# A change to a kernel

A Trainium2 kernel in raw Bass. Each change is traced through the code before it is run; then its result is given, and at the end why.

## The inputs

From the reference program:

~~~python
kernel_name = 'mk_recurrent_d2_jaxref_r8_03f8a8'
~~~

The reference program's inputs, by name, type and shape:

~~~text
L0_attn_x: float32 [8, 512, 128]
L0_attn_Wz: float32 [128, 128]
L0_attn_bz: float32 [128]
L0_attn_Wx: float32 [128, 128]
L0_attn_bx: float32 [128]
L0_attn_WB: float32 [128, 16]
L0_attn_bB: float32 [16]
L0_attn_WC: float32 [128, 16]
L0_attn_bC: float32 [16]
L0_attn_Wdt: float32 [128, 128]
L0_attn_bdt: float32 [128]
L0_attn_A_log: float32 [128, 16]
L0_attn_Wout: float32 [128, 128]
L0_attn_bout: float32 [128]
L0_ffn_router_w: float32 [8, 128]
L0_ffn_w1_w: float32 [8, 512, 128]
L0_ffn_w1_b: float32 [8, 512]
L0_ffn_w2_w: float32 [8, 128, 512]
L0_ffn_w2_b: float32 [8, 128]
L0_ffn_wg_w: float32 [8, 512, 128]
L0_ffn_wg_b: float32 [8, 512]
L1_attn_WQ: float32 [128, 128]
L1_attn_WK: float32 [128, 128]
L1_attn_WV: float32 [128, 128]
L1_ffn_w_ln1: float32 [128]
L1_ffn_Wq: float32 [128, 1024]
L1_ffn_Wkva: float32 [128, 48]
L1_ffn_Wkvb: float32 [16, 512]
L1_ffn_Wo: float32 [1024, 128]
L1_ffn_w_ln2: float32 [128]
L1_ffn_Wgate: float32 [128, 8]
L1_ffn_expert_bias: float32 [8]
L1_ffn_Wg: float32 [8, 128, 64]
L1_ffn_Wu: float32 [8, 128, 64]
L1_ffn_Wd: float32 [8, 64, 128]
L1_ffn_sWg: float32 [1, 128, 64]
L1_ffn_sWu: float32 [1, 128, 64]
L1_ffn_sWd: float32 [1, 64, 128]
~~~

## The kernel

This version passes the check below. Parts that the changes do not touch are left out, as marked.

~~~python
from contextlib import ExitStack
import numpy as np
import concourse.bass as bass
from concourse import mybir
ALU = mybir.AluOpType
ACT = mybir.ActivationFunctionType
AX = mybir.AxisListType.X
F32 = mybir.dt.float32
BF16 = mybir.dt.bfloat16
F32R = mybir.dt.float32r
U32 = mybir.dt.uint32
P = 128
B, L = 8, 512
J = L // P
NS = 16
E, FF = 8, 512
# ... lines 17 to 25 left out
ROWS = 2 * P
# ... lines 27 to 32 left out
WEIGHTS = [
    ("ident", [P, P]), ("sel_bc", [96, 32]), ("mask", [P, P]), ("mask_t", [P, P]), ("cos", [P, L]), ("sin", [P, L]),
    ("one_row", [P, 1]), ("lower", [P, E * E]), ("sel_den", [P, 4]), ("sel_comb", [3 * E, MT * P]),
    ("wz", [P, P]), ("wx", [P, P]), ("wdt", [P, P]), ("wbc", [P, 96]), ("a_log", [P, NS]), ("wout", [P, P]),
    ("bz", [P, 1]), ("bx", [P, 1]), ("bdt", [P, 1]), ("bbc", [96, 1]), ("bout", [P, P]),
    ("router0", [P, E]), ("wexp", [P, E * XW]), ("bexp", [P, E * XB // P]),
    ("before", [P, P]), ("ones", [P, P]), ("steps", [P, T]), ("tiles", [P, NT]),
# ... lines 40 to 45 left out
SETUP_ONLY = {"mask", "mask_t", "wq", "wk", "wq_nope_t", "wkvb_t", "wo_nope", "a_log", "bz", "wq1", "wk1"}
LAYER0_ONLY = {"before", "ones", "steps", "tiles", "router0"}
# ... lines 48 to 51 left out
COUNTS = ("before", "ones", "steps", "tiles")
SCAN_PARTS = ("wdt", "wbc", "bdt", "bbc", "wx", "wz", "bx", "bz", "a_log", "wout", "bout")
OTHERS = ("wq_nope_t", "wkvb_t", "wo_nope", "mask", "mask_t", "wq", "wk", "lower", "wq1", "wk1")
KQ = KD - 1
PER = 2
NC = NS // PER
def two_layers(nc, x, w, out, xs, ys):
    with ExitStack() as ctx:
        def sb(name, shape, dt=F32):
            return ctx.enter_context(nc.sbuf_tensor(name, shape, dt))
        def sems(names, scope=ctx):
            return [scope.enter_context(nc.semaphore(n)) for n in names.split()]
# ... lines 64 to 68 left out
        c = {name: sb("c_" + name, shape) for name, shape in WEIGHTS
             if name not in SETUP_ONLY | LAYER0_ONLY | DRAM_ONLY}
        bank = [ctx.enter_context(nc.psum_tensor(f"bank{i}", [P, 2, L], F32)) for i in range(4)]
        def bk(i):
# ... lines 73 to 79 stand in the diff
        eps = sb("eps", [P, 1])
        wvo = sb("wvo", [P, 4, P])
        vaug = sb("vaug", [P, 2, J, 32])
# ... lines 83 to 87 left out
        scan = scan_tiles(nc, ctx)
# ... lines 89 to 92 left out
        bc_d = nc.dram_tensor("scan_bc", (B, 2 * NS, L), F32, kind="Internal").ap()
        rec_d = nc.dram_tensor("head_recips", (B * 4, P, 16), F32, kind="Internal").ap()
        gate_d = nc.dram_tensor("gates_turned", (B, E, L), F32, kind="Internal").ap()
# ... lines 96 to 111 left out
        scan_of = Scan(nc, scan, c, scan_s, rows_in, bc_d, neg_a, half_bz)
# ... lines 113 to 116 left out
        layer1(nc, sems_of_stage, bk, bank, c, x, ys, out, locals())
# ... lines 118 to 128 left out
SCAN_SEMS = ("sc_dtp sc_bcp sc_zp sc_xp sc_dtr sc_bc sc_bc_out sc_exp sc_parts sc_z sc_dt sc_u sc_a sc_ub sc_scan sc_hc sc_add sc_sum sc_yz "
             "sc_outp sc_rows sc_x")
def scan_tiles(nc, ctx):
    def sb(name, shape, dt=F32):
# ... lines 133 to 139 stand in the diff
    return t.rearrange("p a b -> p (a b)")
class Scan:
    def __init__(self, nc, v, c, s, rows_in, bc_d, neg_a, half_bz):
        self.nc, self.v, self.c, self.s, self.rows_in = nc, v, c, s, rows_in
        self.bc_d, self.neg_a, self.half_bz = bc_d, neg_a, half_bz
    def project(self, what, to, xn_t):
        s, c = self.s, self.c
        weight, rows, sem = {"dt": (c["wdt"][:], P, "sc_dtp"), "bc": (c["wbc"][:, 0:2 * NS], 2 * NS, "sc_bcp"),
                             "x": (c["wx"][:], P, "sc_xp"), "z": (c["wz"][:], P, "sc_zp")}[what]
        self.nc.tensor.matmul(to[0:rows, :], weight, xn_t, start=True, stop=True).then_inc(s[sem], 1)
    def project_out(self, pe, b, to):
        pe.wait_ge(self.s["sc_yz"], b + 1)
        for j in range(J):
            last = self.nc.tensor.matmul(to[:, j * P:(j + 1) * P], self.v["z"][:, j * P:(j + 1) * P], self.c["wout"][:],
                                         start=True, stop=True)
# ... lines 155 to 161 stand in the diff
            eng.wait_ge(self.s["sc_bc_out"], 16 * (b + 1))
        if n >= 2:
            eng.wait_ge(self.s["sc_ub" if what == 0 else "sc_hc"], n - 1)
        first = NS * what + PER * k
        eng.dma_start(self.v["bc_wide"][:, n % 2, what, :, :],
                      self.bc_d[b, first:first + PER, :].partition_broadcast(P)).then_inc(self.rows_in[what][n % 2], 16)
    def take_bc(self, act, b, at):
# ... lines 169 to 175 stand in the diff
        act.wait_ge(s["sc_dtp"], b + 1)
        if b >= 1:
            act.wait_ge(s["sc_dt"], b)
# ... lines 179 to 190 left out
    def decay(self, act, b, k):
# ... lines 192 to 196 left out
        for j in range(PER):
            state = PER * k + j
# ... lines 199 to 212 left out
    def take_x(self, act, b, at):
# ... lines 214 to 216 left out
        self.nc.scalar.activation(self.v["xn_t"][:], at, ACT.Identity, bias=self.c["bx"][:]).then_inc(self.s["sc_x"], 1)
# ... lines 218 to 241 left out
    def weigh(self, dve, b, k):
        n, s, v = b * NC + k, self.s, self.v
        dve.wait_ge(s["sc_scan"], n + 1)
        if k == 0 and b >= 1:
            dve.wait_ge(s["sc_yz"], b)
        dve.wait_ge(self.rows_in[1][n % 2], 16 * (n // 2 + 1))
        to = v["ub"] if k >= 1 else v["y"]
        self.nc.vector.tensor_tensor(to[:], v["state"][:], v["bc_wide"][:, n % 2, 1, :, :], ALU.mult).then_inc(s["sc_hc"], 1)
# ... lines 250 to 264 left out
        self.nc.vector.scalar_tensor_tensor(self.v["rows"][:, b % 3, :, :], at.rearrange("p (j d) -> p j d", j=J), 0.5,
                                            self.c["bout"][:].unsqueeze(1).to_broadcast([P, J, P]),
                                            ALU.mult, ALU.add).then_inc(self.s["sc_rows"], 1)
def route(nc, sems_of_stage, bk, c, x, xs, t):
# ... lines 269 to 272 left out
    with ExitStack() as own:
        def sb(name, shape, dt=F32):
            return own.enter_context(nc.sbuf_tensor(name, shape, dt))
# ... lines 276 to 290 left out
        slot = sb("slot", [P, T, E])
# ... lines 292 to 311 left out
        scan = t["scan_of"]
        x_v = x.rearrange("b (j p) d -> b p j d", p=P)
        with nc.Block() as block:
            @block.sync
            def _(sp):
# ... lines 317 to 369 left out
                for low in (0, 64):
                    for table, name, half in ((t["cos_q"], "cos", even), (t["sin_q"], "sin", odd)):
                        rows = w[name][half, :].unsqueeze(1).to_broadcast([16, 4, L])
                        sp.dma_start(table[low:low + 64, :], rows).then_inc(t["late_in"], 16)
# ... lines 374 to 378 left out
            def _(pe):
                mm = nc.tensor.matmul
# ... lines 381 to 400 left out
                mm(bk(5)[:, P:P + 1], c["before"][:], c["ones"][:, 0:1], start=True, stop=True).then_inc(s["counted_psum"], 1)
# ... lines 402 to 412 left out
                mm(bk(2)[:, 2 * P:3 * P], c["wq1"][:], c["wk1"][:], start=True, stop=True).then_inc(s["both_psum"], 1)
# ... lines 414 to 439 left out
            def _(act):
# ... lines 441 to 465 left out
                latent = bk(1)[:, 0:H * LAT].rearrange("p (t pp par f) -> p t par pp f", t=2, pp=4, par=2)
                for tile in range(2):
                    for par in range(2):
                        last = af(wq_kind[:, 2, tile, 64 * par:64 * par + 64].rearrange("p (f pp) -> p pp f", pp=4),
                                  latent[:, tile, par, :, :], ACT.Copy)
# ... lines 471 to 488 left out
            def _(pool):
                link = chain_of(pool, s["pool_chain"])
                g_ = nc.gpsimd
                g_.memset(eps[:], EPS).then_inc(s["eps_ready"], 1)
                g_.memset(t["minus_half"][:], -0.5)
                g_.memset(t["scan"]["a"][:, :, :, 0:1], 0.0)
                g_.memset(t["ones16"][:], 1.0)
                g_.memset(wvo[:], 0.0).then_inc(s["blank_ready"], 1)
                link(g_.memset(wk_kind[:], 0.0))
                link(g_.memset(vaug[:], 0.0))
                g_.memset(vaug[:, :, :, LAT:LAT + 1], 1.0).then_inc(s["blank_ready"], 1)
                pool.wait_ge(s["scan_in"], 16 * len(SCAN_PARTS))
                g_.tensor_scalar(t["half_bz"][:], c["bz"][:], 0.5, None, ALU.mult).then_inc(s["half_ready"], 1)
                pool.wait_ge(s["biases_in"], 32)
                split = chain_of(pool, s["biases_split"])
                split(g_.memset(t["bias16"][:], 0.0))
                split(g_.tensor_copy(bias_part[:, 0, :], b2[:]))
                split(g_.tensor_tensor(bias_rest[:, 0, :], b2[:], bias_part[:, 0, :], ALU.subtract))
                split(g_.tensor_copy(bias_part[:, 1, :], bias_rest[:, 0, :]))
                split(g_.tensor_tensor(bias_rest[:, 1, :], bias_rest[:, 0, :], bias_part[:, 1, :], ALU.subtract))
                split(g_.tensor_copy(bias_part[:, 2, :], bias_rest[:, 1, :]))
                pool.wait_ge(s["others_in"], 16 * len(OTHERS))
# ... lines 511 to 517 stand in the diff
                        for par in range(2):
                            g_.tensor_copy(wq_kind[:, kind, tile, 64 * par:64 * par + 64].rearrange("p (f pp) -> p pp f", pp=4),
                                           wq[:, tile, par, :, kind:ROPE:2])
                wk = c["wk"][:].rearrange("p (par f) -> p par f", par=2)
                wk_of = wk_kind[:].rearrange("p k (par f) -> p k par f", par=2)
                g_.tensor_copy(wk_of[:, 0, :, 0:16], wk[:, :, 0:ROPE:2])
                g_.tensor_copy(wk_of[:, 0, :, 16:32], wk[:, :, 1:ROPE:2])
                g_.tensor_copy(wk_of[:, 0, :, 32:48], wk[:, :, 32:48])
                g_.tensor_copy(wk_of[:, 1, :, 0:16], wk[:, :, 1:ROPE:2])
                g_.tensor_copy(wk_of[:, 1, :, 16:32], wk[:, :, 0:ROPE:2])
                pool.wait_ge(s["decay_ready"], 1)
                link(g_.tensor_scalar(neg_a[:], neg_a[:], -1.0, None, ALU.mult))
            @block.vector
            def _(dve):
# ... lines 532 to 562 left out
                for k in range(2):
                    best = t["gate2"][:, k, 0:T].unsqueeze(2)
                    link(v.tensor_reduce(best, among[:], AX, ALU.max))
                    link(v.tensor_tensor(firsts[:, k, :, :], among[:], best.to_broadcast([P, T, E]), ALU.is_ge))
# ... lines 567 to 626 left out
def experts0(nc, sems_of_stage, bk, c, xs, ys, t):
    w2, bias16, ones16, expert_of, wexp, bias_cols = t["w2"], t["bias16"], t["ones16"], t["expert_of"], t["w"]["wexp"], t["bias_cols"]
    xn_t_all, scan = t["xn_t_all"], t["scan_of"]
    taken = []
    with ExitStack() as own:
        def sb(name, shape, dt=F32):
            return own.enter_context(nc.sbuf_tensor(name, shape, dt))
# ... lines 634 to 656 left out
        with nc.Block() as block:
            @block.sync
            def _(sp):
# ... lines 660 to 665 left out
                def put(lo, hi):
                    sp.wait_ge(s["yrow_ready"], hi)
                    rows = ys[lo * ROWS:hi * ROWS]
                    sp.dma_start(rows.rearrange("(m p) d -> p m d", p=P), yrow[:, 2 * lo:2 * hi, :]).then_inc(s["y_out"], 16)
# ... lines 670 to 682 left out
            def _(pe):
                mm = nc.tensor.matmul
# ... lines 685 to 754 left out
            def _(act):
# ... lines 756 to 809 left out
            def _(pool):
# ... lines 811 to 826 left out
            def _(dve):
                v = nc.vector
                for m in range(SCAN_TILE, NT + 2):
# ... lines 830 to 850 left out
                    if (at := chunk_due(m - 2)) is not None:
                        scan.weigh(dve, *at)
# ... lines 853 to 879 left out
SLOTS = 24
# ... lines 881 to 891 left out
             z=(2, 5), gate=(32, None), out=(33, 7)),
    2: dict(fetch=(-28, None), bc=(-23, 6), store=(-22, None), dt=(-6, 5), log=(-5, None), make_dt=(-4, None), x=(-1, 6),
            z=(1, 6), gate=(32, None), out=(33, 6)),
# ... lines 895 to 901 stand in the diff
def layer1(nc, sems_of_stage, bk, bank, c, x, ys, out, t):
    vaug, wvo, scan, cos_k, sin_k, cos_q, sin_q = (t[k] for k in "vaug wvo scan_of cos_k sin_k cos_q sin_q".split())
    wq_kind, wk_kind, rec_d, gate_d, xnt_d = (t[k] for k in "wq_kind wk_kind rec_d gate_d xnt_d".split())
    xn_ts = t["scan"]["xn_t"]
    taken = []
    with ExitStack() as own:
        def sb(name, shape, dt=F32):
            return own.enter_context(nc.sbuf_tensor(name, shape, dt))
# ... lines 910 to 921 left out
        kk = sb("kk", [P, 2, L])
        kr = sb("kr", [P, 2, L], F32R)
        turned = sb("turned", [P, 2, L])
        cmp_a, cmp_b = (turned[:, i, 0:J * E * E].rearrange("p (j a b) -> p j a b", j=J, a=E) for i in range(2))
# ... lines 926 to 935 stand in the diff
        work_a, work_b = sb("work_a", [P, L]), sb("work_b", [P, L])
        v1 = sb("v1", [P, J, P])
        neg_max1, den1, rden1 = sb("neg_max1", [P, J]), sb("den1", [P, J]), sb("rden1", [P, J])
# ... lines 939 to 945 left out
        xm, xm_t, ffn = work_a, work_b, work_a
        def rows_of(tile):
            return tile[:].rearrange("p (j d) -> p j d", j=J)
# ... lines 949 to 955 stand in the diff
        s = dict(zip(names.split(), sems_of_stage(" ".join("l1_" + n for n in names.split()), own, taken)))
        max_in = sems_of_stage("l1_max_in0 l1_max_in1", own, taken)
        q_in = sems_of_stage("l1_q_in0 l1_q_in1", own, taken)
        rows_gathered = t["rows_gathered"]
        first_rows = sems_of_stage(" ".join(f"l1_first_rows{j}" for j in range(J)), own, taken)
        key_groups = (((0, 0),), ((1, 0), (3, 3 * P)), ((2, 0),))
        KG = len(key_groups)
        query_groups = (((3, 0),), ((2, 0), (0, 3 * P)), ((1, 0),))
        def due(slot, what):
            b, rest = divmod(slot - WHEN[what], SLOTS)
            return b if rest == 0 and 0 <= b < B else None
        def late(slot, what, by=3):
# ... lines 968 to 975 left out
        def query_rows(eng, b, tile, kind):
# ... lines 977 to 981 left out
            if m >= 3 and kind == 0:
                eng.wait_ge(s["st_psum"], 12 * (m - 2))
            for par in range(2):
                low = 64 * par + 16 * kind
                eng.dma_start(q_all[low:low + 16, m % 3, :, :].bitcast(F32),
                             query_rows_of[tile][64 * par:64 * par + 64, kind, :]).then_inc(q_in[tile], 16)
        def scan_start(b):
            return SCAN_START + SCAN_STRIDE * NC * (b - SCANNED)
        def scan_due(slot, what):
            for b in range(SCANNED, B):
                after, bank_of = SCAN_PIECES[scan_start(b) % SLOTS][what]
                if slot == scan_start(b) + after:
                    return b, bank_of
        def chunk_due(slot, after):
            n, rest = divmod(slot - after - SCAN_START, SCAN_STRIDE)
            return (SCANNED + n // NC, n % NC) if rest == 0 and 0 <= n < (B - SCANNED) * NC else None
        def quad_due(slot, after):
            quad, rest = divmod(slot - after, 6)
            return quad if rest == 0 and 0 <= quad < 4 * B else None
        QUADS, SLOT0, SLOT1 = 4 * B, -SLOTS - 6, SLOTS * B + SLOTS + 2
        with nc.Block() as block:
            @block.sync
            def _(sp):
# ... lines 1005 to 1011 left out
                    sp.dma_start(xn_ts[:, :], xnt_d[b]).then_inc(s["xts_in"], 16)
                def maximum_rows(quad):
                    sp.wait_ge(s["nmt_ready"], quad + 1)
# ... lines 1015 to 1021 stand in the diff
                        sp.wait_ge(s["recip_ready"], quad)
                    sp.dma_start(dens[:, :], o[LAT:P:32, quad % HEADS_KEPT, :]).then_inc(s["dens_in"], 16)
                def spread_reciprocals(quad):
                    sp.wait_ge(s["recip_ready"], quad + 1)
                    sp.dma_start(rec_d[quad], recs[:, :]).then_inc(s["rec_out"], 16)
                def take_reciprocals(quad):
                    sp.wait_ge(s["rec_out"], 16 * (quad + 1))
                    if quad >= 1:
                        sp.wait_ge(s["yn_ready"], quad)
                    row = rec_d[quad].rearrange("(h a) w -> h (a w)", h=4)
                    sp.dma_start(rec_wide[:, :], row.unsqueeze(1).to_broadcast([4, 32, L])).then_inc(s["rec_in"], 16)
                def spread_gates(b):
                    sp.wait_ge(s["gates_t_ready"], b + 1)
                    if b < B - 1:
                        rows = gate_d[b].rearrange("e (j w) -> j e w", j=J)
                        sp.dma_start(rows, gates_rows).then_inc(s["gates_out"], 16)
                    else:
                        sp.dma_start(gate_d[b], gates_t).then_inc(s["gates_out"], 16)
# ... lines 1040 to 1049 left out
                for slot in range(SLOT0, SLOT1):
                    if (b := due(slot, "fetch")) is not None and b >= 1:
                        fetch_x(b)
                    if (quad := quad_due(slot, DENS)) is not None and quad < QUADS - 1:
                        denominators(quad)
                    if (quad := quad_due(slot, SPREAD)) is not None and quad < QUADS - 1:
                        spread_reciprocals(quad)
                    if (quad := quad_due(slot, SPREAD + 1)) is not None and quad < QUADS - 1:
# ... lines 1058 to 1083 left out
            def _(pe):
                mm = nc.tensor.matmul
# ... lines 1086 to 1093 left out
                def keep_clock(to, n):
                    for _ in range(n):
                        mm(to[:, 0:L], t["ident16"][:], t["mask16"][:].unsqueeze(1).to_broadcast([P, J, P]), start=True, stop=True)
                def scores(slot):
                    quad, r = divmod(slot, 6)
                    kg, pr = divmod(r, 2)
                    b, pair = quad // 4, 2 * (quad % 2) + pr
                    if r == 0:
                        pe.wait_ge(max_in[quad % 2], 16 * (quad // 2 + 1))
                        if quad % 4 == 0:
                            pe.wait_ge(s["kk_ready"], b + 1)
                    if slot >= 1:
                        pe.wait_ge(s["p_ready"], slot)
                    for kt, at in key_groups[kg]:
# ... lines 1108 to 1129 stand in the diff
                        if quad % 4 == 0:
                            pe.wait_ge(s["vaug_ready"], b + 1)
                    for kt, at in key_groups[kg]:
                        for pr in range(2):
                            for par in range(2):
                                row = 32 * (2 * pr + par)
                                last = mm(bk(4)[row:row + 32, kt * P:L], vaug[:, b % 2, kt, :],
                                          probs[:, (6 * quad + 2 * kg + pr) % RING, par, at:at + L - kt * P],
                                          start=(kt == 0), stop=(kg == KG - 1))
                    last.then_inc(s["av_done"], 1)
                def maxima(quad, j):
                    pr, g = divmod(j, KG)
                    b, pair = quad // 4, 2 * (quad % 2) + pr
# ... lines 1143 to 1147 left out
                    if 6 * quad + j >= 1:
                        pe.wait_ge(s["max_used"], 6 * quad + j)
                    for i, at in query_groups[g]:
                        n = (i + 1) * P
                        for par in range(2):
                            rows = slice(64 * par, 64 * par + KQ)
                            mm(bank[0][:, par, at:at + n], q_all[rows, quad // 2 % 3, pair, i * P:(i + 1) * P], kr[rows, b % 2, 0:n],
                               start=(at == 0), stop=False)
                def mask_maxima(j):
                    for par in range(2):
                        last = masked(bank[0][:, par, :], t["mask16"], [at + i * P for i, at in query_groups[j % KG]])
                    last.then_inc(s["max_psum"], 1)
                def turn_maxima(quad):
                    pe.wait_ge(s["max_used"], 6 * (quad + 1))
                    to = claim(7, s["nmt_ready"], quad + 1)
                    tr(to[0:4 * J, 0:P], neg_max[:, quad % 2, :, :].rearrange("p h i -> p (h i)"), ident[:]).then_inc(s["nmt_psum"], 1)
                def rows_to_t(to, rows, sem):
                    for j in range(J):
                        last = tr(to[:, j * P:(j + 1) * P], rows[:, j, :], ident[:])
                    last.then_inc(s[sem], 1)
                def queries(b, tile):
# ... lines 1169 to 1171 left out
                    for kind in range(2):
                        last = mm(claim(5 + kind, s["rope_used"], 2 * b + tile + 1), wq_kind[:, kind, tile, :], xr_t[:],
                                  start=True, stop=True)
                    last.then_inc(s["rope_psum"], 1)
                def latents(b, tile):
                    mm(claim(6 + tile, s["lat_ready"], 2 * b + tile + 1), wq_kind[:, 2, tile, :], xr_t[:],
# ... lines 1178 to 1193 left out
                def last_reciprocals():
                    turned_dens = claim(6, s["den_ready"], 1)
                    wide = claim(7, s["yn_ready"], QUADS)
                    rows = o[:, (QUADS - 1) % HEADS_KEPT, :]
                    pe.wait_ge(s["o_ready"], QUADS)
                    for j in range(J):
                        last = mm(turned_dens[:, 4 * j:4 * j + 4], rows[:, j * P:(j + 1) * P], ident[:, LAT:P:32], start=True, stop=True)
                    last.then_inc(s["den_psum"], 1)
                    pe.wait_ge(s["yn_ready"], QUADS - 2)
# ... lines 1203 to 1205 left out
                    pe.wait_ge(s["den_ready"], 1)
                    for j in range(J):
                        for h in range(4):
                            last = mm(wide[32 * h:32 * h + 32, j * P:(j + 1) * P], prob[:, j, h:h + 1].to_broadcast([P, 32]), ident[:],
                                      start=True, stop=True)
                    last.then_inc(s["rec_psum"], 1)
                    for g in range(2, 4):
                        pe.wait_ge(s["yn_ready"], QUADS - 3 + g)
# ... lines 1214 to 1218 left out
                def last_experts():
                    b = B - 1
                    pe.wait_ge(s["max_used"], 6 * QUADS)
# ... lines 1222 to 1234 left out
                    for n, to in enumerate((4, 1, 0, 2)):
                        mm(claim(to, s["hm_ready"], B + n), pick_two[:, n * P:(n + 1) * P], gates_t, start=True, stop=True).then_inc(s["wide_psum"], 1)
                def last_down():
# ... lines 1238 to 1240 left out
                    for n in (MT, 0, 1, 2, 3):
                        if n < MT:
                            pe.wait_ge(s["hm_ready"], B + n)
                        for j in range(J):
                            last = mm(to[:, j * P:(j + 1) * P], hm[:, n, j * P:(j + 1) * P], c["wd1"][:, n * P:(n + 1) * P],
# ... lines 1246 to 1248 left out
                for slot in range(SLOT0, SLOT1):
                    quad, j = divmod(slot + LEAD, 6)
                    if 0 <= slot < SLOTS * B:
# ... lines 1252 to 1264 stand in the diff
                    if (quad := quad_due(slot, 6 - LEAD)) is not None:
                        turn_maxima(quad)
                    if (at := scan_due(slot, "out")) is not None:
# ... lines 1268 to 1277 left out
                    if (b := due(slot, "heads_a")) is not None and b < B - 1:
                        to = claim(5, s["x2_ready"], b + 1)
                        pe.wait_ge(s["yn_ready"], 4 * b + 3)
# ... lines 1281 to 1283 left out
                    if (b := due(slot, "heads_b")) is not None and b < B - 1:
                        pe.wait_ge(s["yn_ready"], 4 * (b + 1))
# ... lines 1286 to 1303 left out
                    if (b := due(slot, "key")) is not None:
# ... lines 1305 to 1307 left out
                        mm(claim(5, s["k_used"], b + 1), wk_kind[:, 0, :], xr_t[:], start=True, stop=True)
                        mm(claim(6, s["k_used"], b + 1), wk_kind[:, 1, :], xr_t[:], start=True, stop=True).then_inc(s["k_psum"], 1)
# ... lines 1310 to 1349 left out
                    if (b := due(slot, "qk1")) is not None:
                        pe.wait_ge(s["xnt_ready"], b + 1)
                        mm(claim(5, s["qk1_ready"], b + 1), t["wqk1"][:], xn_t[:], start=True, stop=True).then_inc(s["qk1_psum"], 1)
                        to = claim(7, s["v1_ready"], b + 1)
                        for j in range(J):
                            last = mm(to[:, j * P:(j + 1) * P], xn_t[:, j * P:(j + 1) * P], c["wv1"][:], start=True, stop=True)
                        last.then_inc(s["v1_psum"], 1)
                    if (b := due(slot, "scores1")) is not None:
                        pe.wait_ge(s["qk1_ready"], b + 1)
                        for g in range(KG):
                            to = claim(5 + g, s["p1_ready"], 3 * b + g + 1)
                            for i, at in query_groups[g]:
                                n = (i + 1) * P
                                mm(to[:, at:at + n], q1[:, i * P:(i + 1) * P], xn_t[:, 0:n], start=True, stop=False)
                                last = mm(to[:, at + i * P:at + n], t["ident16"][:], t["mask16"][:], start=False, stop=True)
                            last.then_inc(s["s1_psum"], 1)
                    if (b := due(slot, "turn1")) is not None:
                        pe.wait_ge(s["p1_ready"], 3 * b + 3)
                        for g in range(KG):
                            to = claim(5 + g, s["pt_ready"], 3 * b + g + 1)
                            for kt, at in key_groups[g]:
                                for i in range(kt, J):
                                    gi, col = {3: (0, 0), 2: (1, 0), 0: (1, 3 * P), 1: (2, 0)}[i]
                                    last = tr(to[:, at + (i - kt) * P:at + (i - kt + 1) * P], p1[:, gi, col + kt * P:col + (kt + 1) * P], ident[:])
                            last.then_inc(s["pt_psum"], 1)
                    if (b := due(slot, "average1")) is not None:
# ... lines 1376 to 1378 left out
                        for i in range(J):
                            for kt in range(i + 1):
                                gk, col = {0: (0, 0), 1: (1, 0), 3: (1, 3 * P), 2: (2, 0)}[kt]
                                last = mm(to[:, i * P:(i + 1) * P], p1_t[:, gk, col + (i - kt) * P:col + (i - kt + 1) * P], v1[:, kt, :],
                                          start=(kt == 0), stop=(kt == i))
# ... lines 1384 to 1393 left out
                            last = down_part(b, j, bk(5))
                        last.then_inc(s["moe_psum"], 1)
                    if slot == LAST_SLOT:
# ... lines 1397 to 1402 stand in the diff
                def exponentials(slot):
                    kg = slot % 6 // 2
                    act.wait_ge(s["st_psum"], slot + 1)
                    if slot >= RING:
                        quad, r = divmod(slot - RING, 6)
                        act.wait_ge(s["av_done"], KG * quad + r // 2 + 1)
                    width = sum(L - kt * P for kt, _ in key_groups[kg])
                    af(probs[:, slot % RING, :, 0:width], bank[1][:, :, 0:width], ACT.Exp, scale=0.125).then_inc(s["p_ready"], 1)
                def take_quad(quad):
                    act.wait_ge(s["av_done"], KG * (quad + 1))
                    if quad >= HEADS_KEPT:
                        act.wait_ge(s["att_psum"], (quad - HEADS_KEPT) // 4 + 1)
                    af(o[:, quad % HEADS_KEPT, :], bk(4), ACT.Copy).then_inc(s["o_ready"], 1)
                def take_maxima(quad):
                    act.wait_ge(s["nmt_psum"], quad + 1)
                    if quad >= 2:
                        act.wait_ge(max_in[quad % 2], 16 * (quad // 2))
                    af(neg_max_t[:, quad % 2, :], bk(7)[0:4 * J, 0:P], ACT.Copy).then_inc(s["nmt_ready"], 1)
# ... lines 1421 to 1437 left out
                for slot in range(SLOT0, SLOT1):
                    if 0 <= slot < SLOTS * B:
                        exponentials(slot)
                    if (b := due(slot - 1, "scores1")) is not None:
                        act.wait_ge(s["max1_ready"], b + 1)
                        act.wait_ge(q_in[0], 96 * (b + 1))
                        for g in range(KG):
# ... lines 1445 to 1511 left out
                    if (b := due(slot, "key")) is not None:
                        act.wait_ge(s["kk_ready"], b + 1)
                        af(kr[:, b % 2, :], kk[:, b % 2, :], ACT.Copy).then_inc(s["kr_ready"], 1)
# ... lines 1515 to 1526 left out
                    if due(slot, "gates_a") == B - 1:
                        silus(B - 1, 0, 5, (7, 5, 6, 4, 1))
                        act.wait_ge(s["gates_psum"], B)
                        af(gates_t, bk(3)[0:E, :], ACT.Copy).then_inc(s["gates_t_ready"], 1)
# ... lines 1531 to 1534 left out
                    if (b := due(slot, "turn_gates")) is not None and b < B - 1:
# ... lines 1536 to 1538 left out
                        af(gates_rows, bk(6)[0:J * E, 0:P], ACT.Copy).then_inc(s["gates_t_ready"], 1)
# ... lines 1540 to 1544 left out
                    if (b := due(slot, "turn1")) is not None:
# ... lines 1546 to 1548 left out
                        for g in range(KG):
                            width = sum(L - kt * P for kt, _ in key_groups[g])
# ... lines 1551 to 1554 left out
                        if b == B - 1:
                            act.wait_ge(s["stored"], 16 * b)
                        af(rows_of(ffn), x2_of(b), ACT.Tanh, scale=0.5).then_inc(s["tanh_ready"], 1)
            @block.gpsimd
# ... lines 1559 to 1567 stand in the diff
                    if slot == SCAN_START - 7:
                        for k in range(2):
                            for what in range(2):
                                scan.load_rows(pool, SCANNED, k, what)
# ... lines 1572 to 1576 left out
                    if (b := due(slot, "gather")) is not None:
# ... lines 1578 to 1581 left out
                        for j in range(J):
                            for k in range(2):
                                g_.indirect_dma_start(
# ... lines 1585 to 1587 left out
                    if (b := due(slot, "roots")) is not None:
                        pool.wait_ge(s["var_ready"], b + 1)
                        link(g_.tensor_scalar(spread2[:], mv[:, :, 1], EPS, None, ALU.add))
                        g_.tensor_tensor(rstd[:], spread2[:], t["minus_half"][:], ALU.pow).then_inc(s["rstd_ready"], 1)
                        pool.wait_ge(s["rstd_ready"], b + 1)
                        link(g_.tensor_tensor(spread2[:], rstd[:], rstd[:], ALU.mult))
                        link(g_.tensor_tensor(spread2[:], spread2[:], mv[:, :, 1], ALU.mult))
                        link(g_.tensor_scalar(spread2[:], spread2[:], EPS, None, ALU.add))
                        g_.tensor_tensor(rrms[:], spread2[:], t["minus_half"][:], ALU.pow).then_inc(s["rrms_ready"], 1)
                    if (b := due(slot, "roots2")) is not None:
                        pool.wait_ge(s["ssq_ready"], b + 1)
                        link(g_.tensor_scalar(mean_sq[:], ssq[:], 1.0 / P, EPS, ALU.mult, ALU.add))
                        g_.tensor_tensor(rrms2[:], mean_sq[:], t["minus_half"][:], ALU.pow).then_inc(s["rrms2_ready"], 1)
            @block.vector
            def _(dve):
# ... lines 1603 to 1609 left out
                def end_first(j):
# ... lines 1611 to 1613 left out
                    link(v.scalar_tensor_tensor(grow0[:, j, :], t["scan"]["rows"][:, 0, j, :], 0.5, grow0[:, j, :], ALU.mult, ALU.mult))
# ... lines 1615 to 1618 left out
                def reduce_maxima(quad, j):
                    pr, g = divmod(j, KG)
                    dve.wait_ge(s["max_psum"], 6 * quad + j + 1)
                    if j == 0 and quad >= 2:
                        dve.wait_ge(s["nmt_psum"], quad - 1)
# ... lines 1624 to 1626 left out
                    last.then_inc(s["max_used"], 1)
                def rope(b, tile):
                    dve.wait_ge(s["rope_psum"], 2 * b + tile + 1)
                    rows = query_rows_of[tile]
# ... lines 1631 to 1644 left out
                def end_rope(b, tile):
                    dve.wait_ge(s["rope_used"], 2 * b + tile + 1)
                    rows = query_rows_of[tile]
                    v.tensor_tensor(rows[:, 0, :], rows[:, 0, :], turned[:, 0, :], ALU.subtract).then_inc(s["rope_ready"], 1)
                    v.tensor_tensor(rows[:, 1, :], rows[:, 1, :], turned[:, 1, :], ALU.add).then_inc(s["rope_ready"], 1)
                def take_heads(quad):
                    dve.wait_ge(s["rec_in"], 16 * (quad + 1))
                    v.tensor_tensor(o[:, quad % HEADS_KEPT, :], o[:, quad % HEADS_KEPT, :], rec_wide[:], ALU.mult).then_inc(s["yn_ready"], 1)
# ... lines 1653 to 1664 left out
                for slot in range(SLOT0, SLOT1):
# ... lines 1666 to 1685 left out
                    if slot == LAST_SLOT + 1:
                        dve.wait_ge(s["den_psum"], 1)
                        v.reciprocal(prob[:, :, 0:4], bk(6)[:, 0:4 * J].rearrange("p (j h) -> p j h", j=J)).then_inc(s["den_ready"], 1)
                        take_heads(QUADS - 2)
                        dve.wait_ge(s["rec_psum"], 1)
                        rows = o[:, (QUADS - 1) % HEADS_KEPT, :]
                        v.tensor_tensor(rows, rows, bk(7), ALU.mult).then_inc(s["yn_ready"], 1)
# ... lines 1693 to 1718 left out
                        link(v.scalar_tensor_tensor(grow0[:], t["scan"]["rows"][:, b % 3, :, :], 0.5, grow0[:], ALU.mult, ALU.mult))
# ... lines 1720 to 1746 left out
                    if (b := due(slot, "key")) is not None:
# ... lines 1748 to 1753 left out
                        v.tensor_tensor(kk[:, b % 2, :], kk[:, b % 2, :], turned[:, 0, :], ALU.add).then_inc(s["kk_ready"], 1)
# ... lines 1755 to 1773 left out
                    if due(slot, "ups_a") == B - 1:
                        for n, at in ((0, 0), (MT, 1), (1, 2), (2, 7), (3, 5)):
                            hidden(B - 1, n, at)
                        for n, at in enumerate((4, 1, 0, 2)):
                            dve.wait_ge(s["wide_psum"], n + 1)
# ... lines 1779 to 1820 left out
                    if (quad := quad_due(slot, INVERT)) is not None and quad < QUADS - 1:
                        dve.wait_ge(s["dens_in"], 16 * (quad + 1))
                        if quad >= 1:
                            dve.wait_ge(s["rec_out"], 16 * quad)
                        v.reciprocal(recs[:], dens[:]).then_inc(s["recip_ready"], 1)
# ... lines 1826 to 1828 left out
def shape_tables():
    rows = np.arange(P)
# ... lines 1831 to 1895 left out
def kernel(**inputs):
# ... lines 1897 to 1906 left out
    for name, _ in WEIGHTS:
# ... lines 1908 to 1911 left out
    ys = nc.dram_tensor("sorted_out", (NT * P, P), F32, kind="Internal").ap()
# ... lines 1913 to 1915 left out
~~~

## The check

Each version is built for the chip and then run in the instruction-level simulator with its race detector on. The run must end, and the outputs must be finite and agree with the reference within bounds. A version can fail by a data race, a semaphore race, a deadlock, NaN or inf, wrong values, a read of memory that it has not written, or a refusal by the build. The simulator fills memory that was never written with NaN and refuses most reads of bytes that still belong to an earlier tile. The race detector takes semaphore waits and drains, with what follows from them, as order. Queue order serves between TensorE's matmuls and transposes, except in the row-tile case below; on another engine it does not order a compute instruction's write after an earlier compute instruction's read, whatever the distance. It also counts as data races, when nothing orders them, two engines on one PSUM bank and 32-partition quadrant, reads included; two matmuls from different row tiles of one tiling mode into one bank and quadrant; and two Pool instructions in which different Q7 cores both read or both write the same 16 partitions, the cores being counted from each operand's start partition. A wait on an engine's compute instruction covers its earlier compute instructions. Most reads of SBUF or PSUM bytes last written under another tensor's name are refused, padding included.

## Change 1, to the kernel above

~~~diff
--- before.py
+++ after.py
@@ -73,7 +73,6 @@
             return bank[i // 2][:, i % 2, :]
         ident16 = sb("ident16", [P, P], BF16)
         mask16 = sb("mask16", [P, P], BF16)
-        mask_t16 = sb("mask_t16", [P, P], BF16)
         neg_a = sb("neg_a", [P, NS])
         half_bz = sb("half_bz", [P, 1])
         minus_half = sb("minus_half", [P, J])
@@ -133,7 +132,7 @@
         return ctx.enter_context(nc.sbuf_tensor("sc_" + name, shape, dt))
     return dict(
         xn_t=sb("xn_t", [P, L]), relu_dt=sb("relu_dt", [P, L]), log_dt=sb("log_dt", [P, L]), dt=sb("dt", [P, L]),
-        bc32=sb("bc32", [2 * NS, L]), z=sb("z", [P, L]), u=sb("u", [P, L]), a=sb("a", [P, 2, PER, L]),
+        bc_rows=sb("bc_rows", [2 * NS + J * E + 4 * J, L]), z=sb("z", [P, L]), u=sb("u", [P, L]), a=sb("a", [P, 2, PER, L]),
         bc_wide=sb("bc_wide", [P, 2, 2, PER, L]),
         ub=sb("ub", [P, PER, L]), state=sb("state", [P, PER, L]), y=sb("y", [P, PER, L]), rows=sb("rows", [P, 3, J, P]))
 def merged(t):
@@ -155,7 +154,7 @@
         last.then_inc(self.s["sc_outp"], 1)
     def store_bc(self, sp, b):
         sp.wait_ge(self.s["sc_bc"], b + 1)
-        sp.dma_start(self.bc_d[b], self.v["bc32"][:, :]).then_inc(self.s["sc_bc_out"], 16)
+        sp.dma_start(self.bc_d[b], self.v["bc_rows"][0:2 * NS, :]).then_inc(self.s["sc_bc_out"], 16)
     def load_rows(self, eng, b, k, what):
         n = b * NC + k
         if k == 0:
@@ -169,7 +168,7 @@
         act.wait_ge(self.s["sc_bcp"], b + 1)
         if b >= 1:
             act.wait_ge(self.s["sc_bc_out"], 16 * b)
-        self.nc.scalar.activation(self.v["bc32"][:], at[0:2 * NS, :], ACT.Identity,
+        self.nc.scalar.activation(self.v["bc_rows"][0:2 * NS, :], at[0:2 * NS, :], ACT.Identity,
                                   bias=self.c["bbc"][0:2 * NS, :]).then_inc(self.s["sc_bc"], 1)
     def take_dt(self, act, b, at):
         af, v, s, c = self.nc.scalar.activation, self.v, self.s, self.c
@@ -511,7 +510,6 @@
                 pool.wait_ge(s["first_in"], 16 * len(FIRST))
                 g_.tensor_copy(t["ident16"][:], c["ident"][:])
                 g_.tensor_copy(t["mask16"][:], c["mask"][:])
-                g_.tensor_copy(t["mask_t16"][:], c["mask_t"][:])
                 wq = c["wq"][:].rearrange("p (t pp par f) -> p t par pp f", t=2, pp=4, par=2)
                 for kind in range(2):
                     for tile in range(2):
@@ -895,7 +893,7 @@
 }
 LEAD = 8
 LAST_SLOT = SLOTS * B - 1
-RING = 3
+RING = 4
 HEADS_KEPT = 5
 ROWS_KEPT = 3
 DENS, INVERT, SPREAD, TAKE = 7, 8, 8, 11
@@ -926,10 +924,11 @@
         q_all = sb("q_all", [P, 3, 4, L], F32R)
         q_kind = sb("q_kind", [P, 3, L])
         neg_max = sb("neg_max", [P, 2, 4, J])
-        turned_rows = sb("turned_rows", [32 + J * E, 2, P])
-        neg_max_t, gates_t = turned_rows[0:4 * J, :, :], kk[32:32 + E, 0, :]
+        turned_rows = t["scan"]["bc_rows"]
+        neg_max_t = turned_rows[2 * NS + J * E:2 * NS + J * E + 4 * J, 0:2 * P].rearrange("r (q p) -> r q p", q=2)
+        gates_t = kk[32:32 + E, 0, :]
         pick_two = kk[32:32 + E, 1, :]
-        gates_rows = turned_rows[32:32 + J * E, 0, :]
+        gates_rows = turned_rows[2 * NS:2 * NS + J * E, 0:P]
         probs = sb("probs", [P, RING, 2, L])
         o = sb("o", [P, HEADS_KEPT, L])
         dens, recs, rec_wide = sb("dens", [P, 16]), sb("recs", [P, 16]), sb("rec_wide", [P, L])
@@ -949,7 +948,7 @@
         names = ("x_in moe0_ready tanh0_ready grow_ready var_ready rstd_ready rrms_ready xn_ready xnt_psum xnt_ready xr_ready xrt_psum xrt_ready "
                  "xts_in k_psum k_used kk_ready kr_ready rope_psum rope_used rope_ready lat_psum lat_ready vaug_psum vaug_ready "
                  "qk1_psum qk1_ready v1_psum v1_ready s1_psum max1_ready p1_ready pt_psum pt_ready rden1_ready av1_psum srow_ready "
-                 "wide_psum den_psum den_ready rec_psum max_psum max_used nmt_psum nmt_ready st_psum p_ready av_done o_ready dens_in recip_ready rec_out rec_in yn_ready "
+                 "wide_psum den_psum den_ready rec_psum max_psum max_used nmt_psum nmt_ready st_psum p_ready cut_ready av_done o_ready dens_in recip_ready rec_out rec_in yn_ready "
                  "att_psum x2_ready ssq_ready rrms2_ready xm_ready xmt_psum xmt_ready logits_psum logits_used shifted exp_ready gates_ready "
                  "gates_psum gates_t_ready gates_out gates_in g1_psum silu1_ready u1_psum hm1_ready hm_ready moe_psum moe_ready tanh_ready "
                  "out_ready stored dve_chain pool_chain moe0_parts tanh0_parts grow_parts pick_ready half0_ready shift_ready")
@@ -1015,7 +1014,7 @@
                     pair = 2 * (quad % 2)
                     rows = q_all[KQ:KQ + 65:64, quad // 2 % 3, pair:pair + 2, :].bitcast(F32)
                     sp.dma_start(rows.rearrange("o h (i w) -> o (h i) w", i=J),
-                                 neg_max_t[0:4 * J, quad % 2, :]).then_inc(max_in[quad % 2], 16)
+                                 neg_max_t[:, quad % 2, :]).then_inc(max_in[quad % 2], 16)
                 def denominators(quad):
                     sp.wait_ge(s["o_ready"], quad + 1)
                     if quad >= 1:
@@ -1108,22 +1107,18 @@
                         n = L - kt * P
                         for par in range(2):
                             rows = slice(64 * par, 64 * par + KD)
-                            mm(bank[1][:, par, at:at + n], kk[rows, b % 2, kt * P:(kt + 1) * P],
-                               q_all[rows, quad // 2 % 3, pair, kt * P:L].bitcast(F32), start=(at == 0), stop=False)
+                            last = mm(bank[1][:, par, at:at + n], kk[rows, b % 2, kt * P:(kt + 1) * P],
+                                      q_all[rows, quad // 2 % 3, pair, kt * P:L].bitcast(F32), start=(at == 0), stop=(kt == key_groups[kg][-1][0]))
+                    last.then_inc(s["st_psum"], 1)
                 def masked(to, table, starts):
                     if len(starts) == 1:
                         return mm(to[:, starts[0]:starts[0] + P], t["ident16"][:], table[:], start=False, stop=True)
                     first, second = (at // P for at in starts)
                     return mm(to.rearrange("p (a w) -> p a w", w=P)[:, first:second + 1:second - first, :], t["ident16"][:],
                               table[:].unsqueeze(1).to_broadcast([P, 2, P]), start=False, stop=True)
-                def mask_scores(slot):
-                    kg = slot % 6 // 2
-                    for par in range(2):
-                        last = masked(bank[1][:, par, :], t["mask_t16"], [at for _, at in key_groups[kg]])
-                    last.then_inc(s["st_psum"], 1)
                 def weigh(quad, kg):
                     b = quad // 4
-                    pe.wait_ge(s["p_ready"], 6 * quad + 2 * kg + 2)
+                    pe.wait_ge(s["cut_ready"], 6 * quad + 2 * kg + 2)
                     if kg == 0:
                         if quad >= 1:
                             pe.wait_ge(s["o_ready"], quad)
@@ -1252,13 +1247,12 @@
                         scores(slot)
                     if 0 <= quad < QUADS:
                         maxima(quad, j)
-                    if 0 <= slot < SLOTS * B:
-                        mask_scores(slot)
                     if 0 <= quad < QUADS:
                         mask_maxima(j)
-                    if slot % 2 == 0 and 2 <= slot <= SLOTS * B:
-                        quad, kg = divmod(slot // 2 - 1, KG)
-                        weigh(quad, kg)
+                    if 3 <= slot < SLOTS * B and slot % 6 in (3, 5):
+                        weigh(slot // 6, slot % 6 // 2 - 1)
+                    if slot == SLOTS * B:
+                        weigh(QUADS - 1, KG - 1)
                     if slot == LAST_SLOT + 1:
                         down_part(B - 2, 1, bk(5))
                         last_reciprocals()
@@ -1397,6 +1391,8 @@
                         to = claim(5, s["moe_ready"], B - 1)
                         pe.wait_ge(s["hm_ready"], B - 1)
                         down_part(B - 2, 0, to)
+                    if 6 <= slot < SLOTS * B and slot % 6 == 0:
+                        weigh(slot // 6 - 1, KG - 1)
             @block.scalar
             def _(act):
                 af = nc.scalar.activation
@@ -1559,9 +1555,17 @@
             def _(pool):
                 link = chain_of(pool, s["pool_chain"])
                 g_ = nc.gpsimd
+                def cut(slot):
+                    pool.wait_ge(s["p_ready"], slot + 1)
+                    for _, at in key_groups[slot % 6 // 2]:
+                        rows = probs[:, slot % RING, :, at:at + P]
+                        last = g_.affine_select(rows, rows, [[0, 2], [1, P]], ALU.is_ge, 0.0, base=0, channel_multiplier=-1)
+                    last.then_inc(s["cut_ready"], 1)
                 for slot in range(SLOT0, SLOT1):
+                    if 0 <= slot < SLOTS * B:
+                        cut(slot)
                     if slot == LAST_SLOT + 1:
-                        pool.wait_ge(s["p_ready"], SLOTS * B)
+                        pool.wait_ge(s["cut_ready"], SLOTS * B)
                         g_.tensor_copy(pick_two.rearrange("e (n w) -> e n w", n=E),
                                        c["ident"][32:32 + E, 32:32 + E].unsqueeze(2).to_broadcast([E, E, 64])).then_inc(s["pick_ready"], 1)
                         pool.wait_ge(s["pick_ready"], 1)
~~~

### Trace

**Step 1. Hunks.**
- `mask_t16` (bf16 [128,128]) is removed.
- `sc_bc32` [32,512] becomes `sc_bc_rows` [80,512]. `store_bc` and `take_bc` use rows 0:32.
- The Pool copy into `mask_t16` is removed.
- `RING` goes from 3 to 4, so `probs` is [128,4,2,512].
- `turned_rows` now names `sc_bc_rows`. `gates_rows` is rows 32:64, columns 0:128. `neg_max_t` is rows 64:80, columns 0:256, viewed as (q p).
- Semaphore `cut_ready` is added, and the `maximum_rows` source is respelled.
- `scores` gains stop flags and increments `st_psum`; `mask_scores` is gone; `weigh` waits on `cut_ready`.
- `weigh` calls move to slots with slot%6 of 3 and 5, to the end of slots with slot%6 of 0, and to slot 192.
- Pool gains `cut(slot)`, and the final Pool wait is on `cut_ready`.

**Step 2. Space.** `probs` grows by 2*512*4 = 4096 B. `mask_t16` frees 256 B and `turned_rows` frees 2*128*4 = 1024 B. `sc_bc_rows` keeps 2048 B per partition. Net growth is 2816 B. The full allocation is in left-out lines, so the total cannot be formed.

**Step 3. Shared rows.** Do the three users of `sc_bc_rows` collide? The row count is 32 + 4*8 + 4*4 = 80. `bc` uses 0:32, gates use 32:64 and maxima use 64:80. These are disjoint partitions, and the engine operands start at 0, 32 and 64. Reads use the same tensor name as the writes. `take_maxima` still holds reuse with `act.wait_ge(max_in[quad % 2], 16 * (quad // 2))` for quad >= 2. The two halves, columns 0:128 and 128:256, are separate. `t["scan"]` is the tile dictionary, as `t["scan"]["xn_t"]` already uses it.

**Step 4. Scores in PSUM.** Key group 1 issues kt=1 at columns 0:384 (start, no stop) and kt=3 at 384:512 (no start, stop). The Trainium skill's PSUM page says `first_mm` clears the bank's bits, so kt=3 finds clear bits and overwrites. Each `par` is its own bank: `bank[1]` is [P,2,512] fp32, 2 KiB per par. The row tiles at 0 and 64 therefore write different banks. `last.then_inc(s["st_psum"], 1)` sits on the last matmul and covers the earlier ones. The count stays one per slot, so `exponentials` waiting `slot + 1` fits. Exp reads widths 512, 512 and 256, all written.

**Step 5. Earlier `st_psum`.** The increment now precedes `maxima` of the same slot. Could `q_all` be overwritten too soon? Rows m wait `12 * (m - 2)`, which covers the scores of m-3 through slot 12(m-2)-1. The maxima of m-3 ran 8 slots (LEAD) earlier in PE order, so they remain covered. The wait for writing `kk` is left out.

**Step 6. Mask arithmetic.** The affine value is -p + j, with pattern `[[0, 2], [1, P]]` over [par, query]. The partition is the key and j the query inside tile kt. Keeping values >= 0 keeps query >= key, which is causal. Each block's first 128 columns are its diagonal: `at` is 0 for kt=0, 0 and 384 for kt=1 and 3, and 0 for kt=2. Later columns are later queries and need no mask. Unmasked exponentials above the diagonal may exceed 1 because the subtracted maximum is causal. They are replaced by 0.0, and overflow would need a scaled gap near 88. The inputs' scale is not printed.

**Step 7. Pool legality and cores.** `probs` is fp32 in SBUF with start partition 0 for both operands, so each Q7 core handles its native 16 partitions. The two selects of group 1 touch disjoint columns. `cut_ready` on the second covers the first. Pool waits `p_ready` slot+1 before the in-place rewrite.

**Step 8. Ring reuse.** Exp for slot 4 overwrites ring entry 0. It waits `av_done >= 1`, the `weigh(0,0)` increment. That weigh waited `cut_ready >= 2`, so cuts 0 and 1 and the PE reads precede the overwrite. Slot 8 overwrites slot 4: quad 0, r=4 gives `av_done >= 3`, which is `weigh(0,2)`, itself behind `cut_ready >= 6`. Slot 191 overwrites 187: quad 31, r=1 gives `av_done >= 94`, which is `weigh(31,0)`.

**Step 9. Weigh schedule.** Slot 3 gives (0,0), slot 5 gives (0,1), the end of slot 6 gives (0,2), slot 9 gives (1,0). Slot 189 gives (31,0), 191 gives (31,1), and 192 gives (31,2). The end branch's `slot < SLOTS * B` avoids a duplicate. All 96 calls appear once, in order.

**Step 10. Deadlock through the ring.** PE `scores(s)` needs exp(s-1), which needs the weigh of the group of s-5. At s=5 it is group 0, issued at slot 3. At s=7 it is group 1, issued at slot 5. At s=9 it is group 2, issued at the end of slot 6. At s=191 the entry is 186, weighed at slot 189. Each weigh precedes its dependant. The cuts needed are also old enough: slot 3 needs cut 1, slot 5 needs cut 3, and the end of slot 6 needs cut 5.

**Step 11. New coupling of Pool and ACT.** Can Pool stall before a cut that PE needs? `roots` waits on `var_ready`, a DVE result. PE at slot R needs cuts only through R-1, already issued before Pool's other work of slot R. A cycle would need Pool to wait on work of a later slot; the full load and gather placements are left out. `take_quad(q)` needs `av_done` 3(q+1), now reached at the end of PE slot 6q+6 instead of its middle. If ACT takes the quad in slot 6q+6 ahead of work that PE awaits in that slot, a cycle could close. ACT's placement is left out. `weigh(q+1,0)` waits `o_ready` only at slot 6q+9, which leaves room.

**Step 12. Tail.** At slot 192 Pool waits `cut_ready` 192. Cut 191 waited `p_ready` 192, so all scores reading `kk` are complete before `pick_two` is written. PE's `weigh(31,2)` waits the same count, so later writes to `bank[1]` remain ordered after exp 191 by transitivity. `masked` remains for `mask_maxima` with `mask16`. No printed line reads `mask_t16`.

**Step 13. Weighing.** No printed line yields a certain fault. The riskiest new access is Pool's in-place write to `probs`. `pe.wait_ge(s["cut_ready"], 6 * quad + 2 * kg + 2)` together with exp's `av_done` wait closes it. Remaining risks are a slot-level cycle through the hidden `take_quad` or Pool placements, and the unseen space total. The forecast is a pass.

Verdict before the run: it passes the check (chance of passing: 77 in 100).

### Result

The version passed the check. It also gave the right result on a Trainium2 chip.

## Why change 1 passed

A near version failed with a data race:

~~~text
RaceCondition: Serialization hazard (Pool instruction with Q7 core 2 reading SBUF partitions 32-47 then Pool instruction with Q7 core 0 reading SBUF partitions 32-47): the earlier instruction is Pool instruction #624 and engine Pool is only synchronized with Pool instructions through #618 when the current instruction issues; two Q7 cores both reading, or both writing, the same 16 SBUF partitions at the same time can corrupt data and hang the Pool engine (seen on trn2 hardware). Make the Pool engine wait for the earlier instruction's completion before it issues the current one.
Earlier instruction:
[cut]
~~~

From that version to this one:

~~~diff
--- before.py
+++ after.py
@@ -1566,5 +1566,5 @@
                         cut(slot)
                     if slot == LAST_SLOT + 1:
-                        pool.wait_ge(s["p_ready"], SLOTS * B)
+                        pool.wait_ge(s["cut_ready"], SLOTS * B)
                         g_.tensor_copy(pick_two.rearrange("e (n w) -> e n w", n=E),
                                        c["ident"][32:32 + E, 32:32 + E].unsqueeze(2).to_broadcast([E, E, 64])).then_inc(s["pick_ready"], 1)
~~~

The easiest place to break was the tail on the Pool engine. `cut(191)` issues an `affine_select` on all 128 partitions of `probs` from partition 0, so Q7 core 2 serves partitions 32-47. The first compute instruction printed for slot 192 is `g_.tensor_copy(pick_two...)`, whose operands start at partition 32. Cores are counted from that start, so core 0 serves partitions 32-47.

The deciding rule, from the check and the message, is that two Pool instructions in which different cores both read, or both write, the same 16 partitions must be separated by a wait or an explicit drain that covers the earlier one's completion. The Trainium skill's GPSIMD page adds that consecutive Pool instructions are no barrier between cores.

`pool.wait_ge(s["cut_ready"], SLOTS * B)` supplies that wait. `cut_ready` rises once per slot, on the last select of each cut, so 192 means cut 191 has finished. The near version waited on `p_ready` for 192. ScalarE raises that before cut 191 runs, and the cut itself already waits for it. The message names core 2, then core 0, on partitions 32-47, with Pool instruction #624 as the earlier one and Pool synchronized only through #618. The count fits the cuts: `p_ready` at 192 implies exp 191, which waited `av_done >= 94`, so `weigh(31,0)` and its `cut_ready >= 188` are covered. Cuts 188 to 191 hold 2, 2, 1 and 1 selects, which are the six instructions #619 to #624, so #624 is the select of cut 191. The wait line is the only line that differs.

The trace in hindsight. The forecast was right, but the trace did not reach the main risk. Step 7 found the cuts themselves safe with start partition 0 and did not compare them with the copy starting at partition 32. Step 12 quoted the decisive count, yet used Pool's wait on it only to order the scores' reads of `kk`; `p_ready` at 192 gives that too. Step 13 therefore named the in-place write to `probs` as riskiest.

Step 11 is false for the last quad: "now reached at the end of PE slot 6q+6 instead of its middle". For q = 31 that slot is 192, and `weigh(QUADS - 1, KG - 1)` still stands mid-slot, under `if slot == SLOTS * B`.

Steps 2, 5 and 11 rested partly on left-out lines. The pass settles the build's space, the feared cycle and, for the test inputs, the range of the unmasked exponentials.

To carry over. When full-partition work is added on Pool, check the next Pool instruction whose operands start at another partition, and require a wait that covers the completion of the added work, such as one on its completion semaphore or on that of a later Pool compute instruction, or an explicit drain, rather than only a wait on the semaphore of its producer.
